# A change to a kernel

A Trainium2 kernel in raw Bass. Each change is traced through the code before it is run; then its result is given, and at the end why.

## The inputs

The reference program's inputs, by name, type and shape:

~~~text
L0_attn_x: float32 [1, 2048, 128]
L0_attn_wq: float32 [128, 128]
L0_attn_w_down: float32 [128, 64]
L0_attn_wk_up: float32 [64, 128]
L0_attn_wv_up: float32 [64, 128]
L0_attn_wo: float32 [128, 128]
L0_ffn_in_proj_w: float32 [384, 128]
L0_ffn_in_proj_b: float32 [384]
L0_ffn_out_proj_w: float32 [128, 128]
L0_ffn_out_proj_b: float32 [128]
L0_ffn_ln1_g: float32 [128]
L0_ffn_ln1_b: float32 [128]
L0_ffn_ln2_g: float32 [128]
L0_ffn_ln2_b: float32 [128]
L0_ffn_wg: float32 [128, 8]
L0_ffn_w1: float32 [8, 128, 512]
L0_ffn_b1: float32 [8, 512]
L0_ffn_w2: float32 [8, 512, 128]
L0_ffn_b2: float32 [8, 128]
~~~

## The kernel

This version passes the check below. Parts that the changes do not touch are left out, as marked.

~~~python
from contextlib import ExitStack
from dataclasses import dataclass
import numpy as np
import concourse.bass as bass
from concourse import mybir
from concourse.alu_op_type import AluOpType as ALU
ACT = mybir.ActivationFunctionType
AX = mybir.AxisListType.X
F32 = mybir.dt.float32
BF16 = mybir.dt.bfloat16
I32 = mybir.dt.int32
P = 128
D = 128
S = 2048
T = S // P
G = 4
GT = T // G
GW = GT * P
E = 8
FF = 512
FC = FF // P
CAP = S // E
H = 16
HD = D // H
NG = 4
GH = H // NG
PAGE = 32
PAGES = S // PAGE
EPS = 1e-5
SCALE = float(HD) ** -0.5
SAFE = 40.0
TINY = 1e-37
MASKED = -1e30
Q_PIECE = (2, 0, 0, 0, 1, 1)
K_PIECE = (0, 1, 0, 2, 0, 1)
HALF = P // 2
HALF_GW = GW // 2
PAIRS = H // 2
SHIFT_ROW = len(Q_PIECE) * HD
MASK_ROW = SHIFT_ROW + 3
PER_TILE = P // PAGE
USED = MASK_ROW + GT * (PER_TILE - 1)
VW = HD + 1
VC = 32
assert USED <= HALF
def score_units(c):
    whole = [(0, 1), (2, 3)]
    units = []
    for j in range(GT * c):
        units.append([[[(h, j, GW * c, GW, 0)] for h in pair] for pair in whole])
    j, q = GT * c, GW * c
    units.append([[[(h, j, q, 4 * P, 0)] for h in pair] for pair in whole])
    units.append([[[(h, j + 1, q + P, 3 * P, 0), (h, j + 3, q + 3 * P, P, 3 * P)] for h in pair] for pair in whole])
    units.append([[[(h, j + 2, q + 2 * P, 2 * P, 0), (h + 2, j + 2, q + 2 * P, 2 * P, 2 * P)] for h in (0, 1)]])
    return units
BLOCKS = [(c, g) for c in range(G) for g in range(NG)]
GROUPS = [(k, group) for k, (c, _) in enumerate(BLOCKS) for group in score_units(c)]
UNITS = [(k, m, banks) for m, (k, group) in enumerate(GROUPS) for banks in group]
FIRST_UNIT = [min(n for n, unit in enumerate(UNITS) if unit[1] == m) for m in range(len(GROUPS))]
LAST_UNIT = [max(n for n, unit in enumerate(UNITS) if unit[1] == m) for m in range(len(GROUPS))]
LAST_GROUP = [max(m for m, group in enumerate(GROUPS) if group[0] == k) for k in range(len(BLOCKS))]
TRIED = LAST_GROUP[NG - 1]
SLOTS = 3
PB = 8
OB = 2
AHEAD = SLOTS + 2
# ... lines 67 to 76 left out
TE = GT * E
EARLY = G - 1
PLAN = {
# ... lines 80 to 84 left out
EARLY_AT = [(min(m for m in range(len(GROUPS)) if GROUPS[m][0] == k) + int(word.split("@")[1]),
             (word[0], int(word[1:].split("@")[0]))) for k in PLAN for word in PLAN[k].split()]
EARLY_PE = [(m, step) for m, step in EARLY_AT if step[0] not in "SZ"]
EARLY_BANK = {step: 7 - GROUPS[m][0] % OB for m, step in EARLY_PE}
LAST_EARLY = {GROUPS[m][0]: step for m, step in EARLY_PE}
EXP_AFTER = {LAST_UNIT[m] + AHEAD + 1: i for m, (step, i) in EARLY_PE if step == "L"}
EARLY_POOL = ("X0 B0 P0 M0 C0 X1 B1 E0 P1 M1 C1 E1 E2 E3 Z0 V0 F0 X2 B2 E4 E5 P2 M2 C2 E6 E7 Z1 V1 F1 "
              "E8 E9 E10 E11 Z2 V2 F2")
ORDER = (
# ... lines 94 to 109 left out
START_WORK = 20
IDLE_WORK = {"C0": (12, 0), "O3": (0, 9), "A3": (0, 3), "P3": (0, 2), "C3": (0, 26), "L3": (0, 4), "R3": (0, 7),
             "K3": (0, 2), "B3": (0, 1)}
def steps(n, engine):
    return [(word[0], int(word[1:])) for word in ORDER[n][engine].split()]
def build(nc, a, out):
    with ExitStack() as ctx:
        def sb(name, shape, dt=F32):
            return ctx.enter_context(nc.sbuf_tensor(name, shape, dt))
        def sem(name):
            return ctx.enter_context(nc.semaphore(name))
        ps = ctx.enter_context(nc.psum_tensor("ps", [P, 8, 512], F32))
# ... lines 122 to 146 left out
        stats = sb("stats", [P, T, 6])
        mv = sb("mv", [P, T, 2])
        var_eps = sb("var_eps", [P, T])
        rstd = sb("rstd", [P, T])
        neg_mean = sb("neg_mean", [P, T])
        offset = sb("offset", [P, T])
        row_max = sb("row_max", [P, T])
# ... lines 154 to 160 left out
        def rows(k):
            return arena[:, S * k:S * (k + 1)].rearrange("p (t d) -> p t d", d=D)
# ... lines 163 to 165 left out
        y1T = arena[:, 4 * S:5 * S], trio[:, S:2 * S]
        prod, pair = ([v.rearrange("p (b n) -> p b n", b=2) for v in both] for both in
            ((arena[:, 10240:11264], trio[:, 2 * S:2 * S + 1024]), (arena[:, 12288:13312], trio[:, 2 * S + 1024:3 * S])))
        quad = [arena[:, at:at + 512].rearrange("p (b n) -> p b n", b=2) for at in (13312, 5120)]
        logit, expo, coef, ranked = ([arena[:, at + P * k:at + P * (k + 1)].rearrange("p (t e) -> p t e", e=E)
                                      for at in (13824, 5632)] for k in range(4))
        pexp = arena[:, 6144:14336].rearrange("p (b n) -> p b n", b=PB)
        rope = [arena[:, at:at + 1024].rearrange("p (k n) -> p k n", k=2) for at in (1024, 5120)]
        REST_SLOT = 5
# ... lines 175 to 210 left out
        top = sb("top", [P, P])
        topT = sb("topT", [GH * T, P])
        piece_dram = nc.dram_tensor("piece_dram", [2, G, len(Q_PIECE), HD, 2, PAIRS, GW], BF16).ap()
        shift_dram = nc.dram_tensor("shift_dram", [H, S], F32).ap()
        row_dram = nc.dram_tensor("row_dram", [H, S], BF16).ap()
        shift3_dram = nc.dram_tensor("shift3_dram", [3, H, S], BF16).ap()
        x_in = [sem(f"x_in{g}") for g in range(G)]
        w_in = [sem(f"w_in{e}") for e in range(E)]
        packed_in, row_in = ([sem(f"{n}{c}") for c in range(G)] for n in ("packed_in", "row_in"))
        wo_in = sem("wo_in")
        const_in, mha_in, route_in, fold_in, att_in, rope_in, template_in = (sem(n) for n in
            ("const_in", "mha_in", "route_in", "fold_in", "att_in", "rope_in", "template_in"))
        prep_pool, prep_dve, prep_act, prep_mm = (sem(n) for n in ("prep_pool", "prep_dve", "prep_act", "prep_mm"))
        ln_part, ln_stats, ln_var, ln_rstd, ln_offset, normed = ([sem(f"{n}_{kind}") for kind in ("rows", "ln1", "ln2", "attn")]
            for n in ("ln_part", "ln_stats", "ln_var", "ln_rstd", "ln_offset", "normed"))
        turned, copied = ([sem(f"{n}_{kind}") for kind in ("rows", "y1", "out", "attn")] for n in ("turned", "copied"))
        mha_mm, mha_read, logit_mm = sem("mha_mm"), sem("mha_read"), sem("logit_mm")
        max_ready, kept, high_mm, low_mm = (sem(n) for n in ("max_ready", "kept", "high_mm", "low_mm"))
        route, logit_sub, exp_ready, pick_ready, place_mm, coef_ready, coef_mm, coefT_ready = (sem(n) for n in
            ("route", "logit_sub", "exp_ready", "pick_ready", "place_mm", "coef_ready", "coef_mm", "coefT_ready"))
        xb_ready, bias_mm, bias_read = (sem(n) for n in ("xb_ready", "bias_mm", "bias_read"))
        high_ready, pair_ready, quad_ready, z_ready = (sem(n) for n in
            ("high_ready", "pair_ready", "quad_ready", "z_ready"))
        z_part, y1_rows, ones_row = sem("z_part"), sem("y1_rows"), sem("ones_row")
        x_new = [sem(f"x_new_{after}") for after in ("ffn0", "attn", "ffn1")]
        proj_mm, rope_part, rot_mm, high_piece, rest_ready, mid_piece, low_piece = (sem(n) for n in
            ("proj_mm", "rope_part", "rot_mm", "high_piece", "rest_ready", "mid_piece", "low_piece"))
        v_mm, v_ready, v_ones = (sem(n) for n in ("v_mm", "v_ready", "v_ones"))
        piece_out = [sem(f"piece_out{i}") for i in range(4)]
        max_in, max_mm, max_read, top_mm, top_ready, top_out = (sem(n) for n in
            ("max_in", "max_mm", "max_read", "top_mm", "top_ready", "top_out"))
        squared, norm_mm, bound, row_ready, within_mm, flag_ready, true_shift, branched = (sem(n) for n in
            ("squared", "norm_mm", "bound", "row_ready", "within_mm", "flag_ready", "true_shift", "branched"))
        row_out, last_row_out, shift_in, shift3_out, shift_out = (sem(n) for n in ("row_out", "last_row_out", "shift_in", "shift3_out", "shift_out"))
        names = "score_mm", "exp_done", "pv_done", "o_turned", "den_ready", "o_read", "den_floor"
        main = Pass(*(sem(n) for n in names), copied[2])
        again = Pass(*(sem(f"{n}_again") for n in names + ("out_turned",)))
        out_mm, stored, idle_ready = sem("out_mm"), sem("stored"), sem("idle_ready")
        block = ctx.enter_context(nc.Block())
        ROWS, LN1, LN2, ATTN = range(4)
        Y1, OUT = 1, 2
        CHAIN, BIAS, MISC = 4, 6, 7
        def cols(g):
            return slice(GW * g, GW * (g + 1))
        def bank_tiles(b):
            return ps[:, b, :].rearrange("p (t d) -> p t d", d=D)
        def rows_of(v, n=GT):
            return v.unsqueeze(1).to_broadcast([P, n, D])
        def group(g):
            return slice(GT * g, GT * (g + 1))
        def by_head(w):
            return w.rearrange("p (pair two d) -> p d two pair", two=2, d=HD)
        def by_half(w):
            return w.rearrange("p (d two pair) -> p d two pair", two=2, d=HD)
        def normed_groups(kind):
            return {ROWS: 0, LN2: G - 1}.get(kind, G)
        def chunk_of_two(v, g):
            return v[:, GT * (g % 2):GT * (g % 2 + 1), :]
        SMALL, MHA, ROUTE, FOLD = 4, 6, 4, 2
        PACK_DMAS, SHIFT_DMAS = 4, 2
        STORE_DMAS = len(set(Q_PIECE))
        BOUNDS, BOUND_LINE = 4, 3
        HELD = 3
        TEMPLATE_DMAS = 2
        ONE, TWO = 4, 5
        def packed_dmas(g):
            return PACK_DMAS + (TEMPLATE_DMAS if g == G - 1 else 0)
        def pair_of(w):
            return (0, 2, 6)[w % 3]
        @block.sync
        def _(sp):
            def load_x(g):
                sp.dma_start(x_tm[:, group(g), :],
                             a["x"][cols(g), :].rearrange("(t p) d -> p t d", p=P)).then_inc(x_in[g], 16)
            load_x(0)
# ... lines 286 to 311 left out
            def load_template(chunks, done):
                for half in range(2):
                    sp.dma_start(packed[HALF * half + SHIFT_ROW:HALF * half + USED, chunks, :, :, :],
                                 a["template"].bitcast(BF16)[:, chunks, :, :, :]).then_inc(done, 16)
            load_template(slice(0, G - 1), template_in)
            def load_packed(from_pairs, pairs, c, done):
                for side in range(2):
                    for half in range(2):
                        src = piece_dram[side, c, :, :, half, from_pairs, :].rearrange("b d p n -> (b d) p n")
                        sp.dma_start(packed[HALF * half:HALF * half + SHIFT_ROW, c, side, pairs, :], src).then_inc(done, 16)
# ... lines 322 to 371 left out
                                 shift_dram.rearrange("(p two) n -> two p n", two=2)[half]).then_inc(shift_in, 16)
                sp.wait_ge(top_mm, 1 + NG)
                for c in range(G):
                    load_packed(slice(0, GH // 2), slice(0, GH // 2), c, max_in)
                sp.wait_ge(max_in, 16 * (SHIFT_DMAS + G * PACK_DMAS * (NG + 1)))
                sp.wait_ge(true_shift, 4)
                sp.dma_start(shift3_dram.rearrange("k h n -> h k n"), shift3).then_inc(shift3_out, 16)
                sp.wait_ge(shift3_out, 16)
                for half in range(2):
                    at = HALF * half + SHIFT_ROW
                    for c in range(G):
                        sp.dma_start(packed[at:at + 3, c, 0, :, :],
                                     shift3_dram[:, PAIRS * half:PAIRS * (half + 1), cols(c)]).then_inc(shift_out, 16)
                sp.wait_ge(shift_out, 16 * 2 * G)
            for g in range(G):
                sp.wait_ge(x_new[2], g + 1)
                sp.dma_start(out[cols(g), :].rearrange("(t p) d -> p t d", p=P),
                             x_tm[:, GT * g:GT * (g + 1), :]).then_inc(stored, 16)
            sp.wait_ge(stored, 16 * G)
        @block.gpsimd
        def _(pool):
            def ln_rsqrt(kind, n, g):
                t, q, with_offset = group(g), G * n + g, g < normed_groups(kind)
                pool.wait_ge(ln_stats[kind], q + 1)
                pool.tensor_scalar(var_eps[:, t], mv[:, t, 1], EPS, None, ALU.add).then_inc(ln_var[kind], 1)
                if with_offset:
                    pool.tensor_scalar(neg_mean[:, t], mv[:, t, 0], -1.0, None, ALU.mult).then_inc(ln_offset[kind], 1)
                pool.wait_ge(ln_var[kind], q + 1)
                pool.tensor_tensor(rstd[:, t], var_eps[:, t], neg_half[:], ALU.pow).then_inc(ln_rstd[kind], 1)
                if with_offset:
                    pool.wait_ge(ln_rstd[kind], q + 1)
                    pool.wait_ge(ln_offset[kind], 2 * (normed_groups(kind) * n + g) + 1)
                    pool.tensor_tensor(offset[:, t], neg_mean[:, t], rstd[:, t], ALU.mult).then_inc(ln_offset[kind], 1)
            def add_bias(n, g):
                pool.wait_ge(x_new[1] if n else x_in[g], g + 1 if n else 16)
                pool.tensor_tensor(xb[n][:, group(g), :], x_tm[:, group(g), :], rows_of(lnb[:, 1, :]),
                                   ALU.add).then_inc(xb_ready, 1)
            def add_experts(n, t):
                k = T * n + t
                pool.wait_ge(pair_ready, k + 1)
                if t >= 2:
                    pool.wait_ge(z_ready, k - 1)
                q = quad[n][:, t % 2, :]
                pool.tensor_tensor(q, pair[n][:, t % 2, 0:2 * D], pair[n][:, t % 2, 2 * D:4 * D],
                                   ALU.add).then_inc(quad_ready, 1)
                pool.wait_ge(quad_ready, 2 * k + 1)
                pool.tensor_tensor(q[:, 0:D], q[:, 0:D], q[:, D:2 * D], ALU.add).then_inc(quad_ready, 1)
                pool.wait_ge(quad_ready, 2 * k + 2)
                if t % GT == 0:
                    pool.wait_ge(bias_read, G * n + t // GT + 1)
                pool.tensor_tensor(y[:, t, :], q[:, 0:D], base[:, t % (2 * GT), :], ALU.add).then_inc(z_ready, 1)
            def normalise(kind, n, g):
                pool.wait_ge(ln_offset[kind], 2 * (normed_groups(kind) * n + g) + 2)
                for t in range(GT * g, GT * (g + 1)):
                    ins = pool.tensor_scalar(y[:, t, :], y[:, t, :], rstd[:, t:t + 1], offset[:, t:t + 1], ALU.mult, ALU.add)
                ins.then_inc(normed[kind], 1)
            def scale_rows(n, g):
                q = G * n + g
                pool.wait_ge(normed[LN1], q + 1)
                pool.wait_ge(turned[Y1], q + 1)
                if q == 0:
                    pool.wait_ge(prep_dve, PREP_DVE)
                pool.tensor_tensor(y[:, group(g), :], y[:, group(g), :], rows_of(g1_rep[:]), ALU.mult).then_inc(y1_rows, 1)
            pool.memset(neg_half[:], -0.5).then_inc(prep_pool, 1)
            pool.wait_ge(prep_pool, 1)
            def feed_forward(n):
                for step, g in steps(n, "pool"):
                    if step == "X":
                        ln_rsqrt(ROWS, n, g)
                    elif step == "P":
                        ln_rsqrt(LN1, n, g)
                    elif step == "Z":
                        ln_rsqrt(LN2, n, g)
                    elif step == "F" and n == 0:
                        ln_rsqrt(ATTN, n, g)
                    elif step == "D":
                        pool.wait_ge(const_in, 16 * SMALL)
                        pool.tensor_scalar(lnb[:], lnb[:], 0.5, None, ALU.mult).then_inc(prep_pool, 1)
                        pool.wait_ge(prep_pool, 2)
                    elif step == "B":
# ... lines 452 to 468 left out
            for word in EARLY_POOL.split():
# ... lines 470 to 474 left out
                elif step == "P":
                    ln_rsqrt(LN1, 1, g)
                elif step == "M":
                    normalise(LN1, 1, g)
                elif step == "C":
                    scale_rows(1, g)
                elif step == "E":
                    add_experts(1, g)
                elif step == "Z":
                    ln_rsqrt(LN2, 1, g)
                elif step == "V":
                    normalise(LN2, 1, g)
                elif step == "F":
                    pool.wait_ge(normed[LN2], EARLY + g + 1)
                    pool.tensor_tensor(y[:, group(g), :], y[:, group(g), :], rows_of(lnb[:, 0, :]), ALU.mult).then_inc(z_part, 1)
                    pool.wait_ge(z_part, G + g + 1)
                    pool.wait_ge(xb_ready, G + g + 1)
                    pool.tensor_tensor(x_tm[:, group(g), :], y[:, group(g), :], xb[1][:, group(g), :],
                                       ALU.add).then_inc(x_new[2], 1)
            feed_forward(1)
        @block.scalar
        def _(act):
            def normalise(kind, n, g, src, dst):
                act.wait_ge(ln_offset[kind], 2 * (normed_groups(kind) * n + g) + 2)
                for t in range(GT * g, GT * (g + 1)):
                    ins = nc.scalar.activation(dst[:, t, :], src[:, t, :], ACT.Identity,
                                               bias=offset[:, t:t + 1], scale=rstd[:, t:t + 1])
                ins.then_inc(normed[kind], 1)
            def copy_turned(kind, n, g, bank, dst):
                act.wait_ge(turned[kind], G * n + g + 1)
                nc.scalar.activation(dst[:, cols(g)], ps[:, bank, :], ACT.Copy).then_inc(copied[kind], 1)
            def gate_exp(n, g):
                act.wait_ge(logit_sub, G * n + g + 1)
                nc.scalar.activation(expo[n][:, group(g), :], logit[n][:, group(g), :], ACT.Exp).then_inc(exp_ready, 1)
            def feed_forward(n):
                for step, g in steps(n, "act"):
                    q, bank = G * n + g, CHAIN + g % 2
                    if step == "A":
                        copy_turned(ROWS, n, g, bank, xT)
                    elif step == "M":
                        normalise(LN1, n, g, y, y)
                    elif step == "C":
                        act.wait_ge(route_in, 16 * ROUTE)
                        act.wait_ge(turned[Y1], q + 1)
                        nc.scalar.activation(y1T[n][:, cols(g)], ps[:, bank, :], ACT.Identity,
                                             bias=g1c[:, 1:2], scale=g1c[:, 0:1]).then_inc(copied[Y1], 1)
                    elif step == "L":
                        gate_exp(n, g)
                    elif step == "D":
                        act.wait_ge(prep_mm, 4 + g)
                        nc.scalar.activation(w12[:, 512 * g:512 * (g + 1)], ps[:, g, :], ACT.Copy).then_inc(prep_act, 1)
                    elif step == "K":
                        act.wait_ge(coef_mm, q + 1)
                        nc.scalar.activation(coefT[0:TE, g, :], ps[0:TE, MISC, P * (2 + g % 2):P * (3 + g % 2)],
                                             ACT.Copy).then_inc(coefT_ready, 1)
                    elif step == "E":
                        t, k = g, T * n + g
                        act.wait_ge(high_mm, k + 1)
                        act.wait_ge(coef_ready, G * n + t // GT + 1)
                        if t >= 2:
                            act.wait_ge(pair_ready, k - 1)
                        for e in range(E // 2, E):
                            cut = slice(D * (e - E // 2), D * (e - E // 2 + 1))
                            ins = nc.scalar.activation(prod[n][:, t % 2, cut], ps[:, t % 2, cut], ACT.Copy,
                                                       scale=coef[n][:, t, e:e + 1])
                        ins.then_inc(high_ready, 1)
                    elif step == "V":
                        normalise(LN2, n, g, y, y)
                    elif step == "S":
                        if g >= 2:
                            act.wait_ge(turned[ATTN], g - 1)
                        act.wait_ge(ln_offset[ATTN], 2 * g + 2)
                        for t in range(GT):
                            ins = nc.scalar.activation(xn[:, GT * (g % 2) + t, :], x_tm[:, GT * g + t, :], ACT.Identity,
                                                       bias=offset[:, GT * g + t:GT * g + t + 1],
                                                       scale=rstd[:, GT * g + t:GT * g + t + 1])
                        ins.then_inc(normed[ATTN], 1)
                    elif step == "T":
                        copy_turned(ATTN, n, g, ONE, xT)
                    elif step == "G":
                        w = g
                        act.wait_ge(rot_mm, w + 1)
                        if w in (4, 5):
                            act.wait_ge(piece_out[w % 4], 16 * STORE_DMAS)
                        elif w >= 6:
                            act.wait_ge(rope_part, 8)
                        nc.scalar.activation(piece[w][0], ps[:, pair_of(w) + 1, :], ACT.Copy).then_inc(high_piece, 1)
                        if w >= 2:
                            act.wait_ge(norm_mm, w - 1)
                        nc.scalar.activation(square[w % 2], ps[:, pair_of(w) + 1, :], ACT.Square).then_inc(squared, 1)
                    elif step == "I":
                        act.wait_ge(rest_ready, g + 1)
                        nc.scalar.activation(piece[g][1], rest[:, g % 2, :], ACT.Copy).then_inc(mid_piece, 1)
                    elif step == "Y":
                        act.wait_ge(v_mm, g + 1)
                        nc.scalar.activation(v_st[:, group(g), :, 0:HD],
                                             ps[:, ONE, :].rearrange("p (t h d) -> p t h d", h=H, d=HD),
                                             ACT.Copy).then_inc(v_ready, 1)
# ... lines 573 to 578 left out
            def exponentials(n, run):
                act.wait_ge(run.score_mm, n + 1)
                if n >= PB:
                    act.wait_ge(run.pv_done, UNITS[n - PB][1] + 1)
                at = 2 * (n % SLOTS)
                nc.scalar.activation(pexp[:, n % PB, :], ps[:, at:at + 2, :].rearrange("p b n -> p (b n)"), ACT.Exp,
                                     scale=SCALE).then_inc(run.exp_done, 1)
            for n in range(LAST_UNIT[TRIED] + AHEAD):
                if n == REST_SLOT:
                    act.wait_ge(low_piece, 2 * G)
                exponentials(n, main)
            act.wait_ge(flag_ready, 1)
            beyond_safe = act.value_load(flag[0:1, 0:1], min_val=0, max_val=H)
            with act.If(beyond_safe > 0):
                for n in range(LAST_UNIT[TRIED] + AHEAD):
                    exponentials(n, again)
                act.wait_ge(again.pv_done, TRIED + 1)
            for n in range(LAST_UNIT[TRIED] + AHEAD, len(UNITS)):
                exponentials(n, main)
                if n in EXP_AFTER:
                    gate_exp(1, EXP_AFTER[n])
            feed_forward(1)
        @block.vector
        def _(dve):
            def ln_stats_of(kind, n, g, src):
                for t in range(GT * g, GT * (g + 1)):
                    ins = dve.bn_stats(stats[:, t, :], src[:, t, :])
                ins.then_inc(ln_part[kind], 1)
                dve.wait_ge(ln_part[kind], G * n + g + 1)
                for t in range(GT * g, GT * (g + 1)):
                    ins = dve.bn_aggr(mv[:, t, :], stats[:, t, :])
                ins.then_inc(ln_stats[kind], 1)
            def by_expert(bank, bank_cols, g):
                return ps[:, bank, bank_cols + TE * g:bank_cols + TE * (g + 1)].rearrange("p (t e) -> p t e", e=E)
            def over_experts(v, g):
                return v[:, group(g)].unsqueeze(2).to_broadcast([P, GT, E])
            def add_attention(g, bank):
                dve.wait_ge(out_mm, g + 1)
                dve.tensor_tensor(x_tm[:, group(g), :], x_tm[:, group(g), :], bank_tiles(bank), ALU.add).then_inc(x_new[1], 1)
            def row_stats(n, g):
                dve.wait_ge(x_new[1] if n else x_in[g], g + 1 if n else 16)
                ln_stats_of(ROWS, n, g, x_tm)
            def add_mha(n, g, bank):
                q = G * n + g
                dve.wait_ge(mha_mm, q + 1)
                dve.wait_ge(ln_rstd[ROWS], q + 1)
                if n == 0:
                    dve.wait_ge(prep_dve, 3)
                for t in range(GT * g, GT * (g + 1)):
                    ins = dve.scalar_tensor_tensor(y[:, t, :], ps[:, bank, D * (t % GT):D * (t % GT + 1)],
                                                   rstd[:, t:t + 1], b_mha[:], ALU.mult, ALU.add)
                ins.then_inc(mha_read, 1)
                dve.wait_ge(mha_read, q + 1)
                ln_stats_of(LN1, n, g, y)
            def sub_max(n, g, bank):
                q, tt = G * n + g, group(g)
                dve.wait_ge(logit_mm, q + 1)
                dve.tensor_reduce(row_max[:, tt], by_expert(bank, 0, g), AX, ALU.max).then_inc(max_ready, 1)
                dve.wait_ge(max_ready, q + 1)
                dve.tensor_tensor(logit[n][:, tt, :], by_expert(bank, 0, g), over_experts(row_max, g),
                                  ALU.subtract).then_inc(logit_sub, 1)
            def pick_expert(n, g):
                q, tt = G * n + g, group(g)
                if n == 0:
                    dve.wait_ge(route_in, 16 * ROUTE)
                dve.wait_ge(exp_ready, q + 1)
                dve.tensor_reduce(row_sum[:, tt], expo[n][:, tt, :], AX, ALU.add).then_inc(route, 1)
                dve.scalar_tensor_tensor(ranked[n][:, tt, :], expo[n][:, tt, :], 1.0, rank[:, tt, :],
                                         ALU.is_ge, ALU.mult).then_inc(route, 1)
                dve.wait_ge(route, 4 * q + 2)
                dve.tensor_reduce(row_pick[:, tt], ranked[n][:, tt, :], AX, ALU.max).then_inc(route, 1)
# ... lines 650 to 653 left out
                dve.tensor_tensor(pick[:, tt, :], ranked[n][:, tt, :], over_experts(row_pick, g),
                                  ALU.is_equal).then_inc(pick_ready, 1)
            def keep_expert(n, g, bank):
                q, tt = G * n + g, group(g)
                dve.wait_ge(place_mm, q + 1)
                dve.wait_ge(pick_ready, 2 * q + 2)
                dve.scalar_tensor_tensor(pick[:, tt, :], by_expert(bank, P, g), float(CAP), pick[:, tt, :],
                                         ALU.is_le, ALU.mult).then_inc(kept, 1)
                dve.wait_ge(kept, q + 1)
                dve.tensor_tensor(coef[n][:, tt, :], pick[:, tt, :], over_experts(gate, g), ALU.mult).then_inc(coef_ready, 1)
                dve.wait_ge(coef_ready, q + 1)
            def add_rows(n, g, bank):
                q = G * n + g
                dve.wait_ge(bias_mm, q + 1)
                dve.wait_ge(y1_rows, q + 1)
                if g >= 2:
                    dve.wait_ge(z_ready, T * n + GT * (g - 1))
                dve.tensor_tensor(chunk_of_two(base, g), bank_tiles(bank), y[:, group(g), :], ALU.add).then_inc(bias_read, 1)
            def low_experts(n, t, bank):
                k = T * n + t
                dve.wait_ge(low_mm, k + 1)
                dve.wait_ge(high_ready, k + 1)
                if t >= 2:
                    dve.wait_ge(quad_ready, 2 * (k - 2) + 1)
                for e in range(E // 2):
                    ins = dve.scalar_tensor_tensor(pair[n][:, t % 2, D * e:D * (e + 1)], ps[:, bank, D * e:D * (e + 1)],
                                                   coef[n][:, t, e:e + 1], prod[n][:, t % 2, D * e:D * (e + 1)],
                                                   ALU.mult, ALU.add)
                ins.then_inc(pair_ready, 1)
            def out_stats(n, g):
                dve.wait_ge(z_ready, T * n + GT * (g + 1))
                ln_stats_of(LN2, n, g, y)
            def feed_forward(n):
                for step, g in steps(n, "dve"):
                    q, tt = G * n + g, group(g)
                    if step == "O":
                        add_attention(g, 2 + g % 2)
                    elif step == "1":
                        dve.memset(coefT[TE:TE + 1, :, :], 1.0).then_inc(ones_row, 1)
                    elif step == "X":
                        row_stats(n, g)
                    elif step == "W":
                        dve.wait_ge(mha_in, 16 * MHA)
                        dve.tensor_copy(bv_rep, bv.to_broadcast([P, D])).then_inc(prep_dve, 1)
                        dve.wait_ge(prep_mm, 2)
                        dve.tensor_tensor(w_mha[:], ps[:, BIAS, 0:D], ident[:], ALU.add).then_inc(prep_dve, 1)
                        dve.tensor_tensor(b_mha[:], ps[:, BIAS, D:2 * D], ob_rep, ALU.add).then_inc(prep_dve, 1)
                        dve.wait_ge(prep_mm, 3)
                        dve.tensor_copy(w_mha[:], ps[:, BIAS, 2 * D:3 * D]).then_inc(prep_dve, 1)
                    elif step == "P":
                        add_mha(n, g, CHAIN + g % 2)
                    elif step == "L":
                        sub_max(n, g, MISC)
# ... lines 707 to 710 left out
                    elif step == "D":
# ... lines 712 to 716 left out
                        dve.tensor_tensor(b12_cols, ps[:, 2, 0:E].unsqueeze(1).to_broadcast([P, GT, E]),
                                          b2_t.unsqueeze(1).to_broadcast([P, GT, E]), ALU.add).then_inc(prep_dve, 1)
                    elif step == "H":
                        dve.wait_ge(prep_mm, 7)
                        dve.wait_ge(const_in, 16 * SMALL)
                        dve.tensor_tensor(b12_big[:], ps[0:TE + 1, 2, P:2 * P].unsqueeze(1).to_broadcast([TE + 1, GT, D]),
                                          tile_is[:].unsqueeze(2).to_broadcast([TE + 1, GT, D]), ALU.mult).then_inc(prep_dve, 1)
                        dve.wait_ge(prep_mm, 8)
                        dve.wait_ge(att_in, 16 * 4)
# ... lines 726 to 736 left out
                    elif step == "J":
# ... lines 738 to 743 left out
                        for k, table in enumerate((cos, sin)):
                            dve.tensor_tensor(rope[w % 2][:, k, :], ps[:, pair_of(w), :], table[:, cols(w // 2)],
                                              ALU.mult).then_inc(rope_part, 1)
                    elif step == "I":
                        w = g
# ... lines 749 to 759 left out
                    elif step == "U":
# ... lines 761 to 763 left out
                        if w % 2 == 0:
# ... lines 765 to 767 left out
                            dve.wait_ge(bound, at + 2)
                            dve.tensor_scalar(line[:, c:c + 1], bound_k[:, c + 1:c + 2], -0.51, None, ALU.mult).then_inc(bound, 1)
                    elif step == "F":
                        if g < G - 1:
                            dve.wait_ge(normed[LN2], g + 1)
                            dve.tensor_tensor(y[:, tt, :], y[:, tt, :], rows_of(lnb[:, 0, :]), ALU.mult).then_inc(z_part, 1)
                            dve.wait_ge(z_part, q + 1)
                            dve.wait_ge(xb_ready, q + 1)
                            dve.tensor_tensor(x_tm[:, tt, :], y[:, tt, :], xb[n][:, tt, :], ALU.add).then_inc(x_new[0], 1)
                        else:
                            dve.wait_ge(ln_stats[LN2], q + 1)
                            for t in range(GT * g, GT * (g + 1)):
                                ins = dve.scalar_tensor_tensor(y[:, t, :], y[:, t, :], mv[:, t, 0:1], lnb[:, 0, :],
                                                               ALU.subtract, ALU.mult)
                            ins.then_inc(z_part, 1)
                            dve.wait_ge(z_part, q + 1)
                            dve.wait_ge(ln_rstd[LN2], q + 1)
                            dve.wait_ge(xb_ready, q + 1)
                            for t in range(GT * g, GT * (g + 1)):
                                ins = dve.scalar_tensor_tensor(x_tm[:, t, :], y[:, t, :], rstd[:, t:t + 1], xb[n][:, t, :],
                                                               ALU.mult, ALU.add)
                            ins.then_inc(x_new[2 * n], 1)
                        if n == 0:
                            dve.wait_ge(x_new[0], g + 1)
                            ln_stats_of(ATTN, n, g, x_tm)
            dve.memset(idle[:], 1.0).then_inc(idle_ready, 1)
            feed_forward(0)
            dve.wait_ge(bound, BOUNDS * G)
            dve.tensor_reduce(bound_q[:], longest[:, 1, :], AX, ALU.max).then_inc(bound, 1)
            dve.wait_ge(bound, BOUNDS * G + 1)
            dve.tensor_scalar(within[:], bound_q[:], bound_k[:, G:G + 1], 2 * SAFE / SCALE, ALU.add, ALU.is_le).then_inc(bound, 1)
            dve.wait_ge(within_mm, 1)
            dve.tensor_scalar(flag[:], ps[0:1, MISC, 0:1], 2.0, float(H), ALU.mult, ALU.add).then_inc(flag_ready, 1)
            def take_output(k, run):
                c, g = BLOCKS[k]
# ... lines 803 to 807 left out
                if k < NG:
                    dve.tensor_scalar(den[:], o_t[:, :, HD], TINY, None, ALU.max).then_inc(run.den_floor, 1)
                    dve.wait_ge(run.den_floor, k + 1)
                dve.reciprocal(den[:], den[:] if k < NG else o_t[:, :, HD]).then_inc(run.den_ready, 1)
# ... lines 812 to 814 left out
                dve.tensor_tensor(attn_n[:, :, HD * g:HD * (g + 1)], o_t[:, :, 0:HD],
                                  den[:].unsqueeze(2).to_broadcast([P, GW // VC, HD]), ALU.mult).then_inc(run.o_read, 1)
                if g == NG - 1:
                    dve.wait_ge(run.o_read, k + 1)
                    dve.transpose(oT[:, cols(c)], attn_n[:].rearrange("p t v -> p (t v)")).then_inc(run.out_turned, 1)
            def early(step, i):
# ... lines 821 to 833 left out
                elif step == "C":
# ... lines 835 to 838 left out
                    dve.tensor_scalar(y1T[1][:, cols(i)], ps[:, bank, :], g1c[:, 0:1], g1c[:, 1:2],
                                      ALU.mult, ALU.add).then_inc(copied[Y1], 1)
                elif step == "L":
                    sub_max(1, i, bank)
# ... lines 843 to 849 left out
                elif step == "H":
                    dve.wait_ge(high_mm, k + 1)
                    if i >= 2:
                        dve.wait_ge(pair_ready, k - 1)
                    for e in range(E // 2, E):
                        cut = slice(D * (e - E // 2), D * (e - E // 2 + 1))
                        ins = dve.tensor_scalar(prod[1][:, i % 2, cut], ps[:, bank, cut], coef[1][:, i, e:e + 1], None, ALU.mult)
                    ins.then_inc(high_ready, 1)
                elif step == "E":
# ... lines 859 to 863 left out
            with dve.If(beyond_safe > 0):
# ... lines 865 to 867 left out
                with dve.Fori(0, NG) as gg:
# ... lines 869 to 874 left out
                    dve.wait_ge(top_out, gg * 16 + 16)
                    dve.tensor_scalar(topT[:], ps[0:GH * T, 0, 0:P], -1.0, None, ALU.mult).then_inc(top_ready, 1)
                dve.wait_ge(shift_in, 16 * 2)
                dve.tensor_copy(shift3[:, 0, :], shift).then_inc(true_shift, 1)
# ... lines 879 to 895 left out
        def _(pe):
            def tile_of(rows, side, pair, t):
                return packed[rows, t // GT, side, pair, P * (t % GT):P * (t % GT + 1)]
            def by_tile(bank, g, lhs, rhs, done):
                for k in range(GT):
                    n = P * (GT * g + k)
                    ins = pe.matmul(ps[:, bank, D * k:D * (k + 1)], lhs[:, n:n + P], rhs, start=True, stop=True)
                ins.then_inc(done, 1)
            misc_read = {"L": logit_sub, "R": kept, "K": coefT_ready}
            misc_steps = [(step, G * n + g) for n in range(2) for step, g in steps(n, "pe") if step in misc_read]
            def misc_free(step, q):
                at = misc_steps.index((step, q))
                if at:
                    last, of = misc_steps[at - 1]
                    pe.wait_ge(misc_read[last], of + 1)
            def turn_rows(kind, g, src, bank):
                for k in range(GT):
                    ins = pe.transpose(ps[:, bank, P * k:P * (k + 1)], src[:, GT * g + k, :], ident[:])
                ins.then_inc(turned[kind], 1)
            def project_out(g, bank):
                pe.wait_ge(copied[OUT], g + 1)
                if g == 0:
                    pe.wait_ge(wo_in, 16 * GH)
                by_tile(bank, g, oT, wqo[:, 1, :], out_mm)
            def mha(n, g, bank):
                if n == 0:
                    pe.wait_ge(prep_dve, 4)
                pe.wait_ge(copied[ROWS], G * n + g + 1)
                by_tile(bank, g, xT, w_mha[:], mha_mm)
            def logits(n, g, bank):
                pe.wait_ge(copied[Y1], G * n + g + 1)
                if n == 0:
                    pe.wait_ge(route_in, 16 * ROUTE)
                for t in range(GT * g, GT * (g + 1)):
                    ins = pe.matmul(ps[:, bank, E * t:E * (t + 1)], y1T[n][:, P * t:P * (t + 1)], wg[:],
                                    start=True, stop=True)
                ins.then_inc(logit_mm, 1)
            def places(n, g, bank):
                pe.wait_ge(pick_ready, 2 * (G * n + g) + 1)
                first, end = GT * g, GT * (g + 1)
                pe.matmul(ps[:, bank, P + E * first:P + E * end], tri_bf[:, 0, :], pick_bf[:, E * first:E * end],
                          start=True, stop=False)
                for back in range(1, end):
                    at = max(first, back)
                    ins = pe.matmul(ps[:, bank, P + E * at:P + E * end], tri_bf[:, 1, :],
                                    pick_bf[:, E * (at - back):E * (end - back)], start=False, stop=(back == end - 1))
                ins.then_inc(place_mm, 1)
            def turn_coef(n, g, bank):
                pe.wait_ge(coef_ready, G * n + g + 1)
                pe.transpose(ps[0:TE, bank, P * (2 + g % 2):P * (3 + g % 2)],
                             coef[n][:, group(g), :].rearrange("p t e -> p (t e)"), ident[:]).then_inc(coef_mm, 1)
            def bias(n, g, bank):
                pe.wait_ge(coefT_ready, G * n + g + 1)
                pe.matmul(ps[:, bank, :], coefT[:, g, :], b12_big[:].rearrange("p t d -> p (t d)"),
                          start=True, stop=True).then_inc(bias_mm, 1)
            def experts(n, t, high, bank):
                pe.matmul(ps[:, bank, :], y1T[n][:, P * t:P * (t + 1)], w12[:, 512 * high:512 * (high + 1)],
                          start=True, stop=True).then_inc(high_mm if high else low_mm, 1)
            def keep_busy(count, bank=3):
                for _ in range(count):
                    pe.matmul(ps[:, bank, :], idle[:, 0:P], idle[:], start=True, stop=True)
            def feed_forward(n):
                for step, g in steps(n, "pe"):
# ... lines 959 to 1022 left out
                    elif step == "E":
# ... lines 1024 to 1030 left out
                        if t >= 2:
                            pe.wait_ge(pair_ready, k - 1)
                        experts(n, t, 0, 2 + t % 2)
                    elif step == "T":
                        if g == 1:
                            pe.wait_ge(copied[ATTN], g)
                        elif g >= 2:
                            pe.wait_ge(v_ready, g - 1)
                        pe.wait_ge(normed[ATTN], g + 1)
                        for k in range(GT):
                            ins = pe.transpose(ps[:, ONE, P * k:P * (k + 1)], xn[:, GT * (g % 2) + k, :], ident[:])
                        ins.then_inc(turned[ATTN], 1)
                    elif step == "J":
                        w = g
                        pe.wait_ge(copied[ATTN], w // 2 + 1)
                        if w == 0:
                            pe.wait_ge(high_ready, T)
                        elif w == 1:
                            pe.wait_ge(pair_ready, T)
                        elif w == 2:
                            pe.wait_ge(bias_read, G)
# ... lines 1052 to 1074 left out
                    elif step == "V":
                        pe.wait_ge(copied[ATTN], min(g + 2, G))
                        if g == G - 1:
                            pe.wait_ge(v_ready, g)
# ... lines 1079 to 1082 left out
            def slot_free(n):
                if n < 2:
                    pe.wait_ge(squared, 2 * G - 1 + n)
                    pe.wait_ge(rest_ready, 2 * G - 1 + n)
                else:
                    pe.wait_ge(v_ready, G)
                    pe.wait_ge(row_ready, G)
                    pe.wait_ge(bound, BOUNDS * G)
            def scores(n, run):
# ... lines 1092 to 1100 left out
                for i in range(len(banks[0])):
                    for b in range(2):
                        h, j, q, w, col = banks[b][i]
                        rows = slice(HALF * b, HALF * b + (USED if j >= GT * c else MASK_ROW))
                        pair = (GH * g + h) // 2
                        ins = pe.matmul(ps[:, 2 * (n % SLOTS) + b, col:col + w], tile_of(rows, 1, pair, j),
                                        packed[rows, c, 0, pair, q - GW * c:q - GW * c + w], start=True, stop=True,
                                        tile_position=(HALF * b, 0))
                ins.then_inc(run.score_mm, 1)
# ... lines 1110 to 1129 left out
            def early_read(step, i):
                done, count = {
                    "O": (x_new[1], i + 1), "A": (copied[ROWS], G + i + 1), "P": (mha_read, G + i + 1),
                    "C": (copied[Y1], G + i + 1), "L": (logit_sub, G + i + 1), "R": (kept, G + i + 1),
                    "K": (coefT_ready, G + i + 1), "B": (bias_read, G + i + 1), "H": (high_ready, T + i + 1),
                    "E": (pair_ready, T + i + 1)}[step]
                pe.wait_ge(done, count)
            def early(at, step, i):
# ... lines 1138 to 1162 left out
            def attend(groups, done, run):
                for m in groups:
                    for n in range(done, min(LAST_UNIT[m] + AHEAD, len(UNITS))):
                        scores(n, run)
                        done = n + 1
                    if m == 2 and run is main:
                        pe.wait_ge(bound, BOUNDS * G + 2)
                        pe.matmul(ps[0:1, MISC, 0:1], within[:], neg_half[0:H, 0:1], start=True, stop=True).then_inc(within_mm, 1)
                    values(m, run)
                    for at, (where, (step, i)) in enumerate(EARLY_PE):
                        if where == m:
                            early(at, step, i)
# ... lines 1175 to 1212 left out
PREP_MM, PREP_DVE = 8, 7
def bf16_bits(x):
    return (x.astype(np.float32).view(np.uint32) >> 16).astype(np.uint16)
def constants():
# ... lines 1217 to 1221 left out
    even = te // H % 2 == 0
    swap = np.where(even[:, None] & (te[None, :] == te[:, None] + H), 1.0, 0.0)
    swap -= np.where(~even[:, None] & (te[None, :] == te[:, None] - H), 1.0, 0.0)
    tile, page = np.arange(S) // P % GT, np.arange(S) % P // PAGE
    q_side = np.zeros((USED - SHIFT_ROW, S))
# ... lines 1227 to 1233 left out
    return {
        "ident": np.eye(P, dtype=np.float32),
        "centre": (np.eye(P) - 1.0 / D).astype(np.float32),
        "tri": bf16_bits(np.stack([np.triu(np.ones((P, P))), np.ones((P, P))], axis=1)),
        "tile_is": ((te[:TE + 1, None] // E == np.arange(GT)[None, :]) | (te[:TE + 1, None] == TE)).astype(np.float32),
        "rank": np.tile(E - np.arange(E, dtype=np.float32), T),
        "head_of": bf16_bits(te[:, None] % H == np.arange(H)[None, :]),
        "rope": rope,
        "swap": swap.astype(np.float32),
        "template": bf16_bits(np.repeat(np.stack([q_side, k_side], axis=1).reshape(-1, 2, G, GW).transpose(0, 2, 1, 3)[:, :, :, None],
                                        PAIRS, axis=3)),
    }
def kernel(**inputs):
# ... lines 1247 to 1263 left out
    a = {k: nc.dram_tensor(f"in_{k}", x.shape, mybir.dt.from_np(x.dtype), kind="ExternalInput").ap()
         for k, x in arrays.items()}
    out = nc.dram_tensor("out_rows", (S, D), F32, kind="ExternalOutput").ap()
# ... lines 1267 to 1270 left out
~~~

## The check

Each version is built for the chip and then run in the instruction-level simulator with its race detector on. The run must end, and the outputs must be finite and agree with the reference within bounds. A version can fail by a data race, a semaphore race, a deadlock, NaN or inf, wrong values, a read of memory that it has not written, or a refusal by the build. The simulator fills memory that was never written with NaN and refuses most reads of bytes that still belong to an earlier tile. The race detector takes semaphore waits and drains, with what follows from them, as order. Queue order serves between TensorE's matmuls and transposes, except in the row-tile case below; on another engine it does not order a compute instruction's write after an earlier compute instruction's read, whatever the distance. It also counts as data races, when nothing orders them, two engines on one PSUM bank and 32-partition quadrant, reads included; two matmuls from different row tiles of one tiling mode into one bank and quadrant; and two Pool instructions in which different Q7 cores both read or both write the same 16 partitions, the cores being counted from each operand's start partition. A wait on an engine's compute instruction covers its earlier compute instructions. Most reads of SBUF or PSUM bytes last written under another tensor's name are refused, padding included.

## Change 1, to the kernel above

~~~diff
--- before.py
+++ after.py
@@ -408,12 +408,7 @@
                                    ALU.add).then_inc(xb_ready, 1)
             def add_experts(n, t):
                 k = T * n + t
-                pool.wait_ge(pair_ready, k + 1)
-                if t >= 2:
-                    pool.wait_ge(z_ready, k - 1)
                 q = quad[n][:, t % 2, :]
-                pool.tensor_tensor(q, pair[n][:, t % 2, 0:2 * D], pair[n][:, t % 2, 2 * D:4 * D],
-                                   ALU.add).then_inc(quad_ready, 1)
                 pool.wait_ge(quad_ready, 2 * k + 1)
                 pool.tensor_tensor(q[:, 0:D], q[:, 0:D], q[:, D:2 * D], ALU.add).then_inc(quad_ready, 1)
                 pool.wait_ge(quad_ready, 2 * k + 2)
@@ -680,6 +675,11 @@
                                                    coef[n][:, t, e:e + 1], prod[n][:, t % 2, D * e:D * (e + 1)],
                                                    ALU.mult, ALU.add)
                 ins.then_inc(pair_ready, 1)
+                dve.wait_ge(pair_ready, k + 1)
+                if t >= 2:
+                    dve.wait_ge(z_ready, k - 1)
+                dve.tensor_tensor(quad[n][:, t % 2, :], pair[n][:, t % 2, 0:2 * D], pair[n][:, t % 2, 2 * D:4 * D],
+                                  ALU.add).then_inc(quad_ready, 1)
             def out_stats(n, g):
                 dve.wait_ge(z_ready, T * n + GT * (g + 1))
                 ln_stats_of(LN2, n, g, y)
~~~

### Trace

1. Hunks.
   - Hunk 1 (`add_experts`, Pool): removes `pool.wait_ge(pair_ready, k + 1)`, the `z_ready, k - 1` wait for t >= 2, and the first add of the `pair` halves into `quad[n][:, t % 2, :]` with its `quad_ready` increment. The in-place add and the add into `y` stay.
   - Hunk 2 (`low_experts`, DVE): after the increment of `pair_ready`, adds waits on `pair_ready` k+1 and `z_ready` k-1, then the same add on DVE, incrementing `quad_ready`.

2. Operands of the moved add. `quad` and `pair` are views of `arena` or `trio` in SBUF, with all partitions starting at 0, and the output has 256 columns. VectorE takes two SBUF tensor inputs, and both start in the same quadrant here. The operands are legal.

3. Does DVE read `pair` before its own writes land? The four `scalar_tensor_tensor` writes end with `ins.then_inc(pair_ready, 1)`, then `dve.wait_ge(pair_ready, k + 1)`. The Trainium skill says the DRAIN after every DVE op does not make a same-engine read-after-write safe, and here a semaphore wait stands between them. This closes.

4. Does the DVE write of quad slot t%2 hit bytes Pool still reads for t-2? With n=0, t=2, k=2 the wait is `z_ready` 1, which is the final add of k=0. That Pool instruction is the last reader of the slot. With t=15, k=15 the wait is 14, so k=13 is finished. This closes.

5. Does the next `low_experts` overwrite `pair` while DVE's moved add reads it? At k=2 the wait is `quad_ready` >= 2*(0)+1 = 1. Pool cannot increment before DVE's first add, because it waits for 1. At general k the value 2k-3 without DVE's add k-2 would need more than (k-2) DVE plus (k-2) Pool increments, which is 2k-4. The value therefore implies the read is over.

6. Pool's first wait, `quad_ready` >= 2k+1. Suppose Pool has performed k increments, for indices 0..k-1. Reaching 2k+1 then needs k+1 DVE increments, so the DVE add k has landed, provided Pool reached k properly. By count this one stands.

7. Pool's second wait, `pool.wait_ge(quad_ready, 2 * k + 2)`. It is meant to see Pool's own in-place add `q[:, 0:D] += q[:, D:2*D]` complete before the add into `y` reads `q[:, 0:D]`. Can another increment supply the value?
   - k=0: DVE add 0 gives 1. Pool issues its in-place add, which would give 2. DVE goes on to t=1: `low_experts` waits only on `low_mm`, `high_ready` and DVE's own `pair_ready`, and the waits on `quad_ready` and `z_ready` are left out because t < 2. DVE add 1 then increments `quad_ready`, and nothing orders it after Pool's increment.
   - So the value 2 is reached either as DVE 0 + Pool 0 or as DVE 0 + DVE 1. In the second case Pool's wait for 2 passes with its in-place add unfinished.
   - Middle trip, k=7: Pool waits for 16. DVE add 8 waits only for `z_ready` 7, that is index 6. DVE add 8 can therefore land before Pool's in-place add 7: 9 DVE increments plus 7 Pool increments make 16.
   - Last, k=15 of n=0: the rival would be DVE add 16, in the next pass, with t=0 and no `z_ready` wait. Much work lies between, but the earlier trips already fail.

8. Is there another line that orders DVE add k+1 after Pool's in-place add k? The candidates in `low_experts` are `low_mm`, `high_ready`, `quad_ready` 2(k+1-2)+1 = 2k-1, and `z_ready` k. The value 2k-1 needs only index k-1's DVE add, as step 5 shows, and `z_ready` k covers index k-1. None names Pool's add k. On Pool, the increments of the old version were all in one chain, each waited for; now two engines feed one count without mutual order. The suspicion becomes the finding. A consequence is that the add into `y` may read `q[:, 0:D]` before the in-place write completes. Both are Pool instructions on the same partitions, and the wait was the order the detector would accept.

9. Deadlock. Pool's add into `y` at t % 4 == 0 waits for `bias_read`, from DVE `add_rows`. DVE at t=6 now needs `z_ready` 5, thus index 4, thus `bias_read` 2. Previously `quad_ready` 9 sufficed, which came before that wait. Whether `add_rows` of group 1 precedes expert step 6 on DVE lies in the `ORDER` lines left out, so this stays open. Trips 0 and 1 run before it in either case.

10. `early` step E of DVE is partly left out; for n=1 Pool's `E0`..`E11` in `EARLY_POOL` depend on DVE's increments, presumably through the same function. The verdict does not rest on it.

11. Weighing. The unordered pair of increments on `quad_ready` is present from t=0 and t=1 of the first feed-forward on every schedule; a hang would need an unseen order, and stale values would follow from the same early wait. The forecast is a semaphore race on `quad_ready`, with Pool's wait for 2k+2 open to DVE's increment of the next tile.

Verdict before the run: it fails with a semaphore race (chance of passing: 4 in 100).

### Result

The version failed with a semaphore race.

~~~text
SemaphoreRace: DVE (I-2187) increments semaphore 184:quad_ready from 2 to 3 and is not ordered after Pool (I-411)'s wait for it >= 2, which can be met by Pool (I-409) (incremented it to 2) and also by this update: on hardware the wait may pass after either.
~~~

## Trying a fix

Step 7 found it, at k=0: I-2187 is DVE's add for tile 1, I-411 Pool's wait for 2, I-409 Pool's in-place add. A repair needs separate counts per engine; summing inside `pair` also removes the `z_ready` wait that step 9 left open.

~~~diff
--- before.py
+++ after.py
@@ -230,6 +230,6 @@
             ("route", "logit_sub", "exp_ready", "pick_ready", "place_mm", "coef_ready", "coef_mm", "coefT_ready"))
         xb_ready, bias_mm, bias_read = (sem(n) for n in ("xb_ready", "bias_mm", "bias_read"))
-        high_ready, pair_ready, quad_ready, z_ready = (sem(n) for n in
-            ("high_ready", "pair_ready", "quad_ready", "z_ready"))
+        high_ready, pair_ready, half_sum, quad_ready, z_ready = (sem(n) for n in
+            ("high_ready", "pair_ready", "half_sum", "quad_ready", "z_ready"))
         z_part, y1_rows, ones_row = sem("z_part"), sem("y1_rows"), sem("ones_row")
         x_new = [sem(f"x_new_{after}") for after in ("ffn0", "attn", "ffn1")]
@@ -410,7 +410,10 @@
                 k = T * n + t
                 q = quad[n][:, t % 2, :]
-                pool.wait_ge(quad_ready, 2 * k + 1)
-                pool.tensor_tensor(q[:, 0:D], q[:, 0:D], q[:, D:2 * D], ALU.add).then_inc(quad_ready, 1)
-                pool.wait_ge(quad_ready, 2 * k + 2)
+                pool.wait_ge(half_sum, k + 1)
+                if t >= 2:
+                    pool.wait_ge(z_ready, k - 1)
+                pool.tensor_tensor(q[:, 0:D], pair[n][:, t % 2, 0:D], pair[n][:, t % 2, D:2 * D],
+                                   ALU.add).then_inc(quad_ready, 1)
+                pool.wait_ge(quad_ready, k + 1)
                 if t % GT == 0:
                     pool.wait_ge(bias_read, G * n + t // GT + 1)
@@ -670,5 +673,5 @@
                 dve.wait_ge(high_ready, k + 1)
                 if t >= 2:
-                    dve.wait_ge(quad_ready, 2 * (k - 2) + 1)
+                    dve.wait_ge(quad_ready, k - 1)
                 for e in range(E // 2):
                     ins = dve.scalar_tensor_tensor(pair[n][:, t % 2, D * e:D * (e + 1)], ps[:, bank, D * e:D * (e + 1)],
@@ -677,8 +680,6 @@
                 ins.then_inc(pair_ready, 1)
                 dve.wait_ge(pair_ready, k + 1)
-                if t >= 2:
-                    dve.wait_ge(z_ready, k - 1)
-                dve.tensor_tensor(quad[n][:, t % 2, :], pair[n][:, t % 2, 0:2 * D], pair[n][:, t % 2, 2 * D:4 * D],
-                                  ALU.add).then_inc(quad_ready, 1)
+                dve.tensor_tensor(pair[n][:, t % 2, 0:2 * D], pair[n][:, t % 2, 0:2 * D], pair[n][:, t % 2, 2 * D:4 * D],
+                                  ALU.add).then_inc(half_sum, 1)
             def out_stats(n, g):
                 dve.wait_ge(z_ready, T * n + GT * (g + 1))
~~~

`half_sum` counts only DVE's adds and `quad_ready` only Pool's, so neither wait can be met by the other engine. Pool's add k-2 finishes before DVE rewrites that `pair` slot, and `z_ready` k-1 guards the `quad` slot. DVE no longer waits behind `bias_read`, so step 9's hang should not arise. Risks are one more semaphore and a use of `quad_ready` in left-out lines; both look small. Chance of passing: 85 in 100.

The patched version passed the check.

The run confirms separate counts for the two engines; it was not on a chip. The patch cures the fault and keeps the first add on DVE, but the sum stays in `pair`, so that slot is held until Pool's add has read it. "DVE no longer waits behind `bias_read`" is false: at t=7 `quad_ready` 6 needs index 5, after index 4's add and `bias_read` 2. The `z_ready` wait moved to Pool. "A repair needs separate counts per engine" is too strong: one count would also do if DVE's next increment were ordered after Pool's in-place add.

## Why change 1 failed

The deciding rule is that an increment which a wait for at least a count did not count, and which can supply the awaited value, must be ordered after the wait, or after the increments that the wait counted. DVE's add for tile 1 is ordered after neither Pool's wait for 2 nor Pool's in-place add. Before the change Pool made every increment of `quad_ready` and waited for each in turn.

Harm on a chip is unclear and was not run. Pool's operands start at partition 0, so each core reads only what it wrote; the stale-read case in the Trainium skill's GPSIMD Engine Reference concerns a different core.

The trace in hindsight. Steps 7 and 8 decided it, and both hold: the rival sum exists, and the waits in `low_experts` reach only index k-1.

Step 9's deadlock stays open. The patched version takes the `z_ready` wait off DVE, so its pass does not test whether DVE at t=6 would have hung; that rests on the left-out `ORDER` lines. Step 10's "presumably through the same function" was a guess about left-out lines, which the verdict did not use. Step 11's "stale values would follow" claims more than the code shows, and the stale read was not run.

To carry over. When one of two semaphore-counted steps moves to another engine, check every wait on that count for whether an increment that it does not count can supply the awaited value. Such an increment is safe if it is ordered after the wait or after the increments that the wait counts. Here the second tile, where the `t >= 2` waits are skipped, shows it first.
